# A change to a kernel

A Trainium2 kernel in raw Bass. Each change is traced through the code before it is run; then its result is given, and at the end why.

## The inputs

The reference program's inputs, by name, type and shape:

~~~text
x: float32 [1250, 768]
src: int32 [20000]
dst: int32 [20000]
edge_weight1: float32 [20000, 1]
L0_gnn_W_ah: float32 [768, 768]
L0_gnn_b_ah: float32 [768]
L0_gnn_W0: float32 [768, 768]
L0_gnn_a_src0: float32 [4, 192]
L0_gnn_a_dst0: float32 [4, 192]
L0_gnn_b0: float32 [768]
L0_gnn_W1: float32 [768, 768]
L0_gnn_a_src1: float32 [4, 192]
L0_gnn_a_dst1: float32 [4, 192]
L0_gnn_b1: float32 [768]
L0_gnn_W2: float32 [768, 768]
L0_gnn_a_src2: float32 [4, 192]
L0_gnn_a_dst2: float32 [4, 192]
L0_gnn_b2: float32 [768]
L0_gnn_W_out: float32 [2304, 768]
L0_gnn_b_out: float32 [768]
L0_mix_Wq: float32 [768, 768]
L0_mix_Wk: float32 [768, 768]
L0_mix_Wv: float32 [768, 768]
L0_mix_Wo: float32 [768, 768]
L0_mix_proj: float32 [256, 64]
L0_ffn_q_w: float32 [768, 768]
L0_ffn_q_b: float32 [768]
L0_ffn_k_w: float32 [768, 768]
L0_ffn_k_b: float32 [768]
L0_ffn_ao_w: float32 [768, 768]
L0_ffn_ao_b: float32 [768]
L0_ffn_recipe: float32 [96, 32]
L0_ffn_ctx_pat: float32 [96, 12]
L0_ffn_basis_emb: float32 [32, 768]
L0_ffn_basis_A: float32 [32, 768, 64]
L0_ffn_vout_w: float32 [64, 768]
L0_ffn_vout_b: float32 [768]
L0_ffn_up_w: float32 [768, 384]
L0_ffn_up_b: float32 [384]
L0_ffn_down_w: float32 [384, 768]
L0_ffn_down_b: float32 [768]
L0_ffn_n1_g: float32 [768]
L0_ffn_n1_b: float32 [768]
L0_ffn_n2_g: float32 [768]
L0_ffn_n2_b: float32 [768]
~~~

## The kernel

This version passes the check below. Parts that the changes do not touch are left out, as marked.

~~~python
from contextlib import ExitStack
import concourse.bass as bass
from concourse import mybir
F32 = mybir.dt.float32
I32 = mybir.dt.int32
U32 = mybir.dt.uint32
BF16 = mybir.dt.bfloat16
F32R = mybir.dt.float32r
ALU = mybir.AluOpType
ACT = mybir.ActivationFunctionType
AX = mybir.AxisListType
N, D = 1250, 768
# ... lines 13 to 33 left out
        self.eng, self.sem, self.n, self.i, self.per, self.start = eng, sem, 0, None, 0, 0
# ... lines 35 to 54 left out
def weight_view(w):
    return w.rearrange("(k p) n -> p k n", p=128)
# ... lines 57 to 73 left out
def front(nc, g):
    with ExitStack() as ctx:
        sb = lambda n, s, d=F32: ctx.enter_context(nc.sbuf_tensor(n, s, d))
        ps = lambda n, s: ctx.enter_context(nc.psum_tensor(n, s, F32))
        sem = g.sem
# ... lines 79 to 92 left out
        before = sb("fr_before", [T, T])
# ... lines 94 to 112 left out
        with nc.Block() as block:
            @block.sync
            def _(sp):
# ... lines 116 to 118 left out
                sp.dma_start(wv[:], weight_view(g.mix_Wv)).then_inc(wv_in, 16)
# ... lines 120 to 126 left out
            def _(e):
# ... lines 128 to 138 left out
                with e.Fori(0, NT // 2) as i:
                    for par in range(2):
# ... lines 141 to 147 left out
                        e.tensor_tensor(sl[:, par], stage[:, par], sh[:, par].bitcast(F32), ALU.subtract).then_inc(sl_ok, 1)
                        e.tensor_copy(g.xnT[:, :, bass.ds(n * T, T)], stage[:, par]).then_inc(xnT_ok, 1)
            @block.vector
            def _(e):
# ... lines 152 to 166 left out
                def pair(i):
                    for par in range(2):
                        n = i * 2 + par
                        e.wait_ge(tr_ok, n)
                        e.tensor_scalar(xn[:, par], x[:, n, :], mv[:, n, 0:1], rstd[:, bass.ds(n, 1)],
                                        ALU.subtract, ALU.mult).then_inc(xn_ok, 1)
                        if isinstance(n, int) and n == 1:
                            for k in range(KT):
                                e.wait_ge(wvh_ok, k + 1)
                                e.tensor_tensor(wvl[:, k], wv[:, k], wvh[:, k].bitcast(F32), ALU.subtract).then_inc(wvl_ok, 1)
# ... lines 177 to 194 left out
                seq.step(e.scalar_tensor_tensor(out=idxf[:], in0=key[:, 0:EB], scalar=spare[:], in1=first[:],
                                                op0=ALU.subtract, op1=ALU.mult))
                seq.step(e.tensor_scalar(g.edge_cell[:], idxf[:], spare[:], None, ALU.add))
            @block.scalar
            def _(e):
# ... lines 200 to 202 left out
                def values_out(n):
                    e.wait_ge(v_ok, n + 3)
                    e.activation(g.v[:, n, :].rearrange("p (c h d) -> p c h d", c=2, h=MP)[:, :, :, 0:DH],
                                 vps[0:T, :, 0:HALF].rearrange("p c (h d) -> p c h d", h=MP), ACT.Copy).then_inc(v_out, 1)
                def pair(i):
                    for par in range(2):
# ... lines 209 to 211 left out
                        e.activation(stage[:, par].rearrange("p (c k) t -> p c (k t)", c=2),
                                     tr[:, par, :, 0:3 * T], ACT.Copy).then_inc(st_ok, 1)
                        if is_first(n):
                            e.wait_ge(wv_in, 16)
                            for k in range(KT):
                                e.activation(wvh[:, k], wv[:, k], ACT.Copy).then_inc(wvh_ok, 1)
# ... lines 218 to 265 left out
def mix(nc, g, blocks):
# ... lines 267 to 269 left out
    with ExitStack() as ctx:
        sb = lambda n, s, d=F32: ctx.enter_context(nc.sbuf_tensor("mx_" + n, s, d))
        ps = lambda n, s: ctx.enter_context(nc.psum_tensor("mx_" + n, s, F32))
        sem = lambda n: g.sem("mx_" + n)
# ... lines 274 to 295 left out
        wk_in, wq_in, wo_in, pr_in = sem("wk_in"), sem("wq_in"), sem("wo_in"), sem("pr_in")
# ... lines 297 to 313 left out
        with nc.Block() as block:
            @block.sync
            def _(sp):
# ... lines 317 to 319 left out
                for w, dram, into, used in ((wk, g.mix_Wk, wk_in, None), (wq, g.mix_Wq, wq_in, None)):
                    sp.dma_start(w[:], weight_view(dram)[:, :, 0:128]).then_inc(into, 16)
                sp.dma_start(wo[:], weight_view(g.mix_Wo)).then_inc(wo_in, 16)
                with sp.Fori(1, MP) as m:
                    sp.wait_ge(klin, m)
                    sp.dma_start(wk[:], weight_view(g.mix_Wk)[:, :, bass.ds(m * 128, 128)]).then_inc(wk_in, 16)
                    sp.wait_ge(qlin, m)
                    sp.dma_start(wq[:], weight_view(g.mix_Wq)[:, :, bass.ds(m * 128, 128)]).then_inc(wq_in, 16)
# ... lines 328 to 342 left out
            def _(e):
# ... lines 344 to 431 left out
                e.wait_ge(wo_in, 16)
# ... lines 433 to 457 left out
            def _(e):
                def linear_out(m, which):
# ... lines 460 to 462 left out
                    e.activation(lin[:], LQ[:, 0:N], ACT.Copy, scale=NORM).then_inc(lin_ok, 1)
                def pair(m, last):
                    for t in range(NT):
                        e.wait_ge(kdd, m * NT + t + 1)
                        e.activation(kf[:, t], DD[0:T, (t + 1) % 2, :], ACT.Copy).then_inc(kf_ok, 1)
# ... lines 468 to 475 left out
                    for s in range(NT + 2):
# ... lines 477 to 484 left out
                        if t >= 0:
                            e.wait_ge(qtr, m * NT + t + 1)
                            e.wait_ge(out_ok, m * NT + max(t - 1, 0))
                            e.activation(qfT[:, t % 2].rearrange("p c t -> p (c t)"), TT[:, t % 2, 0:4 * T],
                                         ACT.Copy).then_inc(qfT_ok, 1)
# ... lines 490 to 493 left out
                e.wait_ge(wo_in, 16)
                e.wait_ge(cx_ok, 2 * MP)
                for k in range(KT):
                    e.activation(woh[:, k], wo[:, k], ACT.Copy).then_inc(woh_ok, 1)
                for t in range(NT):
# ... lines 499 to 501 left out
                    e.activation(sh[:, t % 2].rearrange("p (c k) t -> p c (k t)", c=2),
                                 LQ[:, 0:1024].rearrange("p (c n) -> p c n", c=2)[:, :, 0:3 * T], ACT.Copy).then_inc(ost, 1)
            @block.vector
            def _(e):
# ... lines 506 to 511 left out
                e.tensor_tensor(fl[:], fraw[:], fh[:].bitcast(F32), ALU.subtract).then_inc(pdone, 1)
# ... lines 513 to 516 left out
                def split(dst, m, which):
# ... lines 518 to 521 left out
                    for h in range(2):
                        e.tensor_tensor(dst[head[1 - h], h], lin[head[h]], dst[head[h], h].bitcast(F32), ALU.subtract).then_inc(sp_ok, 1)
                diag_of = lambda bank: DD[0:T, bank, 0:256].rearrange("p (t h r) -> p t h r", t=2, h=2)[:, :, :, 0]
                def pair(m, last):
# ... lines 526 to 540 left out
                    e.scalar_tensor_tensor(out=kbias[:], in0=dk[:], scalar=-1.0,
                                           in1=CO[0:T, 0:2].unsqueeze(1).to_broadcast([T, NT, 2]),
                                           op0=ALU.mult, op1=ALU.subtract).then_inc(kb_ok, 1)
# ... lines 544 to 553 left out
                    for s in range(NT + 3):
                        if s < NT:
# ... lines 556 to 559 left out
                            e.scalar_tensor_tensor(out=nb[:, s % 2], in0=qm[:, s % 2], scalar=-1.0, in1=dq[:, s],
                                                   op0=ALU.mult, op1=ALU.subtract).then_inc(nb_ok, 1)
# ... lines 562 to 578 left out
                for k in range(KT):
                    e.wait_ge(woh_ok, k + 1)
                    e.tensor_tensor(wol[:, k], wo[:, k], woh[:, k].bitcast(F32), ALU.subtract).then_inc(wol_ok, 1)
                def low(t):
                    e.wait_ge(ost, t + 1)
                    e.tensor_tensor(sl[:, t % 2].rearrange("p (c k) t -> p c (k t)", c=2),
                                    LQ[:, 0:1024].rearrange("p (c n) -> p c n", c=2)[:, :, 0:3 * T],
                                    sh[:, t % 2].rearrange("p (c k) t -> p c (k t)", c=2).bitcast(F32), ALU.subtract).then_inc(olo, 1)
                low(0)
                for t in range(NT):
                    if t + 1 < NT:
                        low(t + 1)
# ... lines 591 to 595 left out
def lift(nc, g):
    with ExitStack() as ctx:
        sb = lambda n, s, d=F32: ctx.enter_context(nc.sbuf_tensor("li_" + n, s, d))
        ps = lambda n, s: ctx.enter_context(nc.psum_tensor("li_" + n, s, F32))
        sem = lambda n: g.sem("li_" + n)
# ... lines 601 to 634 left out
        hi_ok, wl_ok, started = sem("hi_ok"), sem("wl_ok"), sem("started")
# ... lines 636 to 638 left out
        with nc.Block() as block:
            @block.sync
            def _(sp):
                sp.dma_start(bah[:], g.gnn_b_ah.rearrange("(k p) -> p k", p=128), allow_slow_non_contiguous=True).then_inc(b_in, 16)
                for p in range(2):
                    sp.dma_start(wa[:, p], weight_view(g.gnn_W_ah)[:, :, p * 128:(p + 1) * 128]).then_inc(wa_in[p], 16)
                for i in range(2):
                    sp.dma_start(w[:, i], weight_view(W[i])).then_inc(w_in[i], 16)
                for i in range(GL):
# ... lines 648 to 651 left out
                    if i == 1:
                        sp.wait_ge(watt_ok, 4)
                        sp.dma_start(w[:, 0], weight_view(W[2])).then_inc(w_in[0], 16)
# ... lines 655 to 672 left out
            def _(e):
                for k in range(2, KT):
                    e.wait_ge(x1_mm, k - 1)
                    e.dma_start(wa[:, k % 2], weight_view(g.gnn_W_ah)[:, :, k * 128:(k + 1) * 128]).then_inc(wa_in[2 + k % 2], 16)
                e.wait_ge(x1_ok, KT)
                for l in range(GL):
                    with e.Fori(0, NT // 2) as i:
                        for p in range(2):
# ... lines 681 to 686 left out
                            e.tensor_tensor(xl[:, p], x1T[:, :, cols], xs[:, p].bitcast(F32), ALU.subtract).then_inc(xs_ok, 1)
            @block.tensor
            def _(e):
# ... lines 690 to 721 left out
                for l, layer in enumerate(ORDER):
                    e.wait_ge(wl_ok, l + 1)
                    low = wlow[:, l % 2]
                    with e.Fori(0, NT // 2) as i:
                        for p in range(2):
# ... lines 727 to 730 left out
                            for c in range(2):
                                for k in range(KT):
                                    for x, y in ((xs, HIGH[l]), (xs, low), (xl, HIGH[l])):
# ... lines 734 to 743 left out
            def _(e):
# ... lines 745 to 749 left out
                e.activation(rows[:], A[0:2 * GI, 0:N], ACT.Copy).then_inc(rows_ok, 1)
                e.sem_inc(h_out, 1)
                def high(l):
                    e.wait_ge(w_in[l % 2], (32, 16, 48)[l])
                    e.activation(HIGH[l][:], w[:, l % 2], ACT.Copy).then_inc(hi_ok, 1)
                high(0)
                high(1)
                for l, layer, start, end in ((0, 2, 0, 5), (1, 1, 0, 3), (1, 1, 3, 5), (2, 0, 0, 5)):
                    if start > 0:
                        high(2)
                    with e.Fori(start, end) as i:
                        for p in range(2):
# ... lines 762 to 764 left out
                            e.activation(ho[:, p].rearrange("p (c n) -> p c n", c=2),
                                         (A, B)[p][0:T, 0:1024].rearrange("p (c n) -> p c n", c=2)[:, :, 0:HALF],
                                         ACT.Copy).then_inc(h_out, 1)
# ... lines 768 to 770 left out
                    if l == 0:
                        e.wait_ge(h_mm, NT + 1)
                        e.dma_start(w[:, 0], weight_view(W[0])).then_inc(w_in[0], 16)
# ... lines 774 to 776 left out
                for b, (t0, t1) in enumerate(((0, 4), (4, 8), (8, 10))):
                    ins = e.activation(rows[:, t0 * T:t1 * T], A[0:2 * GI, b * 512:b * 512 + (t1 - t0) * T], ACT.Copy)
                ins.then_inc(uvt_ok, 1)
            @block.vector
            def _(e):
                seq = Tally(e, dve)
                def low(l):
                    e.wait_ge(hi_ok, l + 1)
                    e.tensor_tensor(wlow[:, l % 2], w[:, l % 2], HIGH[l][:].bitcast(F32), ALU.subtract).then_inc(wl_ok, 1)
# ... lines 786 to 797 left out
                for s in range(NT + 1):
# ... lines 799 to 801 left out
                    if s > 0:
                        bank = (B, A)[(s - 1) % 2]
                        e.wait_ge(mt_mm, s)
                        for b, (d0, d1) in enumerate(((0, 4), (4, 8), (8, 10))):
# ... lines 806 to 809 left out
                    if s in (5, 7):
                        low((s - 5) // 2)
# ... lines 812 to 815 left out
                for i in range(GI):
                    if i == 7:
                        low(2)
# ... lines 819 to 829 left out
                seq.mark(e.tensor_tensor(uv[:, :, 0:GI], d_term, m1[:], ALU.subtract))
                seq.settle()
                e.scalar_tensor_tensor(out=uv[:, :, GI:2 * GI], in0=d_term, scalar=0.2, in1=m1[:], op0=ALU.mult,
                                       op1=ALU.subtract).then_inc(uv_ok, 1)
def graph(nc, g):
    RING = 4
    HC = GC + 1
    STEPS = 2 * NT
    LAST = GI // 2 - 1
    def over_pairs(e, pair):
        pair(0)
        with e.Fori(1, LAST) as i:
            pair(i)
        pair(LAST)
    first = lambda i: isinstance(i, int) and i == 0
    last = lambda i: isinstance(i, int) and i == LAST
    with ExitStack() as ctx:
        sb = lambda n, s, d=F32: ctx.enter_context(nc.sbuf_tensor("gr_" + n, s, d))
        ps = lambda n, s: ctx.enter_context(nc.psum_tensor("gr_" + n, s, F32))
        sem = lambda n: g.sem("gr_" + n)
        tile = lambda t: slice(t * T, (t + 1) * T)
        cnt = sb("cnt", [T, NT, N])
        ub, vb = sb("ub", [T, 2, N]), sb("vb", [T, 2, N])
        h = sb("h", [T, 2, NT, HC])
        ring = sb("ring", [T, RING, N])
        bias = sb("bias", [T, GI * GC])
# ... lines 856 to 861 stand in the diff
        den_ok, rec_ok, sc_ok, bi_ok = sem("den_ok"), sem("rec_ok"), sem("sc_ok"), sem("bi_ok")
        uv_in = [sem("uv_in0"), sem("uv_in1")]
        h_in = [sem("h_in0"), sem("h_in1")]
        sent = [sem("sent0"), sem("sent1")]
        ones_ok, loop_ok = sem("ones_ok"), sem("loop_ok")
        a_ok, t_ok, e_ok, p_ok, mm, acc_out, node_ok, dve = (
            sem(n) for n in ("a_ok", "t_ok", "e_ok", "p_ok", "mm", "acc_out", "node_ok", "dve"))
        with nc.Block() as block:
            @block.sync
            def _(sp):
                def fetch(n, p):
                    sp.dma_start(ub[:, p], g.uv[bass.ds(n, 1), :].rearrange("a n -> (a n)").partition_broadcast(T)).then_inc(uv_in[p], 16)
                    sp.dma_start(vb[:, p], g.uv[bass.ds(n + GI, 1), :].rearrange("a n -> (a n)").partition_broadcast(T)).then_inc(uv_in[p], 16)
                    sp.dma_start(h[:, p, :, 0:GC], g.h[bass.ds(n, 1)].rearrange("a (t p) c -> p (a t) c", p=T)).then_inc(h_in[p], 16)
                fetch(0, 0)
                for q in range(NT // 2):
                    sp.dma_start(cnt[:, 2 * q:2 * q + 2], g.table[2 * q * T * N:2 * (q + 1) * T * N].rearrange(
                        "(t p n) o -> p t (n o)", p=T, n=N)).then_inc(cnt_in[q], 16)
                for i, b in enumerate((g.gnn_b0, g.gnn_b1, g.gnn_b2)):
                    sp.dma_start(bias[:, i * D:(i + 1) * D], b.partition_broadcast(T)).then_inc(b_in, 16)
                fetch(1, 1)
                with sp.Fori(0, GI // 2 - 1) as i:
# ... lines 884 to 889 stand in the diff
                nodes = g.node.rearrange("(t p) (i c) -> p t i c", p=T, c=GC)
                e.wait_ge(b_in, 48)
                with e.Fori(0, GI // 2) as i:
                    for p in range(2):
                        n = i * 2 + p
                        e.wait_ge(sc_ok, n + 1)
                        e.tensor_tensor(node[:, p], node[:, p], bias[:, bass.ds(n * GC, GC)].unsqueeze(1).to_broadcast([T, NT, GC]),
                                        ALU.add).then_inc(bi_ok, 1)
                        e.wait_ge(bi_ok, n + 1)
                        e.sem_inc(started, 1)
                        e.tensor_scalar(node[:, p], node[:, p], 0.0, None, ALU.max).then_inc(node_ok, 1)
                        e.wait_ge(node_ok, n + 1)
                        e.sem_inc(started, 1)
                        e.dma_start(nodes[:, :, bass.ds(n, 1), :].rearrange("p t i c -> p t (i c)"), node[:, p]).then_inc(sent[p], 16)
                for s in sent:
                    e.wait_ge(s, 16 * GI // 2)
            @block.scalar
            def _(e):
                def sums(i, j):
                    p, s = j // NT, j % NT
                    if s == 0:
# ... lines 911 to 913 left out
                def take(n):
# ... lines 915 to 917 left out
                    for b in range(5):
                        e.activation(raw[:, 2 * b:2 * b + 2], acc[0:T, b].rearrange("p (d c) -> p d c", d=2)[:, :, 0:HC],
                                     ACT.Copy).then_inc(acc_out, 1)
# ... lines 921 to 937 left out
            def _(e):
# ... lines 939 to 942 left out
                def scale(n, p, turns):
                    e.wait_ge(acc_out, (n + 2) * 5)
                    e.tensor_scalar(den[:], raw[:, :, GC], 1e-16, None, ALU.add).then_inc(den_ok, 1)
# ... lines 946 to 950 left out
                    for d in range(NT):
                        ins = e.tensor_scalar(node[:, p, d], raw[:, d, 0:GC], rec[:, d:d + 1], None, ALU.mult)
# ... lines 953 to 975 left out
                        for s in (2 * q, 2 * q + 1):
                            e.tensor_tensor(cnt[:, s, tile(s)], cnt[:, s, tile(s)], g.ident[0:T, 0:T], ALU.add).then_inc(loop_ok, 1)
                i_is = lambda i, v: isinstance(i, int) and i == v
                loops(0)
                bound(0, 0)
                over_pairs(e, pair)
            @block.tensor
            def _(e):
                e.sem_inc(mm, RING)
                e.sem_inc(acc_out, 5)
                e.wait_ge(ones_ok, 1)
                with e.Fori(0, GI // 2) as i:
                    for j in range(STEPS):
                        p, s = j // NT, j % NT
                        e.wait_ge(p_ok, i * STEPS + j + 1)
                        if s == 0:
                            e.wait_ge(h_in[p], i * 16 + 16)
                        for d in range(NT):
                            if s == 0 and d % 2 == 0:
                                e.wait_ge(acc_out, (i * 2 + p) * 5 + d // 2 + 1)
                            ins = e.matmul(acc[0:T, d // 2, d % 2 * 256:d % 2 * 256 + HC], ring[:, j % RING, tile(d)],
# ... lines 997 to 1016 stand in the diff
        wh_ok, wl_ok, lo_ok = sem("wh_ok"), sem("wl_ok"), sem("lo_ok")
        stats_ok, started = sem("stats_ok"), sem("started")
        in_, sent = [sem("in0"), sem("in1")], [sem("sent0"), sem("sent1")]
        tr_mm, st_ok, mm, xm_ok, pre_ok, x_ok = (sem(n) for n in ("tr_mm", "st_ok", "mm", "xm_ok", "pre_ok", "x_ok"))
        with nc.Block() as block:
            @block.sync
            def _(sp):
# ... lines 1024 to 1035 stand in the diff
                        n, c = i * 2 + (u + 2) // 3, (u + 2) % 3
                        if not last or u < 4:
                            sp.wait_ge(tr_mm, i * 6 + u + 1)
                            third(n, c, u % 2)
                with sp.Fori(0, NT // 2 - 1) as i:
                    pair(i, False)
                pair(NT // 2 - 1, True)
            @block.gpsimd
            def _(e):
                def fetch(n, p):
                    rows = bass.ds(n * T, T)
                    e.dma_start(xt[:, p], g.x[rows, :]).then_inc(in_[p], 16)
                    e.dma_start(mt[:, p], g.mix_out[rows, :]).then_inc(in_[p], 16)
                def pair(i, last):
                    for p in range(2):
                        n = i * 2 + p
                        e.wait_ge(x_ok, n + 1)
                        e.sem_inc(started, 1)
                        e.dma_start(g.xj[bass.ds(n * T, T), :], g.y[:, n, :]).then_inc(sent[p], 16)
                        if not last:
                            fetch(n + 2, p)
# ... lines 1057 to 1064 left out
            def _(e):
# ... lines 1066 to 1072 left out
                def pair(i, last):
                    for u in range(6):
# ... lines 1075 to 1078 left out
                        if c == 0:
                            e.wait_ge(pre_ok, i * 2 + p)
                        for k in range(KT):
                            if k % KC == 0:
                                e.wait_ge(wl_ok, (c * KT + k) // KC + 1)
                            for hf in range(2):
                                for x, w in ((sh, wh), (sh, wl), (sl, wh)):
                                    ins = e.matmul(O[0:T, p, hf, 0:HALF], x[:, u % 2, k], w[:, c * KT + k, hf * HALF:(hf + 1) * HALF],
                                                   start=(c == 0 and k == 0 and x is sh and w is wh),
                                                   stop=(c == 2 and k == KT - 1 and x is sl))
                        ins.then_inc(mm, 1)
                e.sem_inc(pre_ok, 1)
                turn(0, 0)
                with e.Fori(0, NT // 2 - 1) as i:
                    pair(i, False)
                pair(NT // 2 - 1, True)
            @block.scalar
            def _(e):
                def high(i, u):
                    e.wait_ge(tr_mm, i * 6 + u + 1)
                    e.wait_ge(mm, i * 6 + max(u - 1, 0))
# ... lines 1100 to 1106 stand in the diff
                with e.Fori(1, NT // 2) as i:
                    for u in range(6):
                        high(i, u)
            @block.vector
            def _(e):
                def low(i, u):
                    e.wait_ge(st_ok, i * 6 + u + 1)
                    e.tensor_tensor(sl[:, u % 2].rearrange("p (b k) t -> p b (k t)", b=2), TR[:, u % 2, :, 0:3 * T],
                                    sh[:, u % 2].rearrange("p (b k) t -> p b (k t)", b=2).bitcast(F32), ALU.subtract).then_inc(lo_ok, 1)
                low(0, 0)
                for c in range(KO // KC):
                    e.wait_ge(wh_ok, c + 1)
                    e.tensor_tensor(wl[:, c * KC:(c + 1) * KC], raw[:, c % 2], wh[:, c * KC:(c + 1) * KC].bitcast(F32),
                                    ALU.subtract).then_inc(wl_ok, 1)
                e.wait_ge(b_in, 16)
                low(0, 1)
                def finish(n, p, i):
                    e.wait_ge(in_[p], i * 32 + 32)
                    e.tensor_tensor(xt[:, p], xt[:, p], mt[:, p], ALU.add).then_inc(xm_ok, 1)
                    e.wait_ge(mm, 3 * n + 3)
                    e.tensor_tensor(tmp[:, p].rearrange("p (c n) -> p c n", c=2), O[0:T, p, :, 0:HALF],
# ... lines 1128 to 1136 left out
                def pair(i, last):
                    for u in range(6):
                        if not last or u < 4:
                            low(i, u + 2)
# ... lines 1141 to 1146 left out
def route(nc, g):
# ... lines 1148 to 1154 left out
    with ExitStack() as ctx:
        sb = lambda n, s, d=F32: ctx.enter_context(nc.sbuf_tensor("ro_" + n, s, d))
        ps = lambda n, s: ctx.enter_context(nc.psum_tensor("ro_" + n, s, F32))
        sem = lambda n: g.sem("ro_" + n)
# ... lines 1159 to 1193 left out
        with nc.Block() as block:
# ... lines 1195 to 1216 left out
            def _(e):
                e.memset(ones[:], 1.0).then_inc(ones_ok, 1)
                e.memset(vs[:], 0.0).then_inc(ones_ok, 1)
                with e.Fori(0, NT // 2) as i:
                    for p in range(2):
# ... lines 1222 to 1226 left out
                        e.tensor_tensor(g.nTl[:, :, cols], stage[:, p], g.nTh[:, :, cols].bitcast(F32), ALU.subtract).then_inc(nT_ok, 1)
            @block.vector
            def _(e):
# ... lines 1230 to 1254 left out
                for t in range(NT):
                    e.tensor_scalar(g.y[:, t], g.y[:, t], mv[:, t, 0:1], rstd[:, t:t + 1], ALU.subtract, ALU.mult).then_inc(y_ok, 1)
# ... lines 1257 to 1260 left out
                def centre(n, p):
                    e.tensor_scalar(z[:, p], g.y[:, n, :], mv2[:, n, 0:1], rstd[:, bass.ds(n, 1)],
                                    ALU.subtract, ALU.mult).then_inc(z_ok, 1)
# ... lines 1264 to 1311 left out
            def _(e):
# ... lines 1313 to 1320 left out
                def pair(i):
                    for p in range(2):
# ... lines 1323 to 1330 left out
                        e.activation(selT[:], S2[0:NN, 0:T], ACT.Copy).then_inc(selT_ok, 1)
# ... lines 1332 to 1341 left out
                def turn_values(n):
                    e.wait_ge(vsT_mm, n + 1)
                    e.activation(vsT[:], S2[0:RANK, 128:128 + T], ACT.Copy).then_inc(vsT_ok, 1)
# ... lines 1345 to 1423 left out
def attend(nc, g):
    STEPS = 2 * NT
# ... lines 1426 to 1428 left out
    PW = 256
    with ExitStack() as ctx:
        sb = lambda n, s, d=F32: ctx.enter_context(nc.sbuf_tensor("at_" + n, s, d))
        ps = lambda n, s: ctx.enter_context(nc.psum_tensor("at_" + n, s, F32))
        sem = lambda n: g.sem("at_" + n)
        qw, wql = shared(nc, sb, ("at_qw", [128, KT, 128], F32), ("wql", [128, KT, 128], F32R))
        kw, wkl = shared(nc, sb, ("at_kw", [128, KT, 128], F32), ("wkl", [128, KT, 128], F32R))
        qb, kb = sb("qb", [128, KT]), sb("kb", [128, KT])
        wqh, wkh = sb("wqh", [128, KT, 128], F32R), sb("wkh", [128, KT, 128], F32R)
        qf = kf = sb("qkf", [128, N])
        qq, kh, kl = sb("qq", [128, 2, N], F32R), sb("kh", [128, 2, N], F32R), sb("kl", [128, 2, N], F32R)
        nmax, part, sums, rc = sb("nmax", [T, 2]), sb("part", [T, SLOTS, 3]), sb("sums", [T, SLOTS]), sb("rc", [T, SLOTS])
        A = sb("A", [T, 2, N])
        ph, pl = sb("ph", [T, 2, NT, PW], F32R), sb("pl", [T, 2, NT, PW], F32R)
        zeros = sb("zeros", [T, PW - 2 * T])
        vraw = sb("vraw", [T, NT, 128])
        vp = sb("vp", [T, NT, 2, 128], F32R)
        twice = sb("twice", [128, DH])
        ot = sb("ot", [128, 2, PW])
        S, O = ps("S", [128, 2, 3, 512]), ps("O", [128, 2, 512])
        b_in, qw_in, kw_in, ws_ok = sem("b_in"), sem("qw_in"), sem("kw_in"), sem("ws_ok")
# ... lines 1450 to 1455 stand in the diff
        s_mm, max_ok, exp_ok, tt_mm, at_v, at_a, av_mm, rc_ok, ao_ok = (
            sem(n) for n in ("s_mm", "max_ok", "exp_ok", "tt_mm", "at_v", "at_a", "av_mm", "rc_ok", "ao_ok"))
        def over_pairs(e, pair):
            with e.Fori(0, MP - 1) as m:
                pair(m, False)
            pair(MP - 1, True)
        def turned(dst, u, b):
            t0, t1 = BANK[b]
            return (dst[:, u // 2 % 2, t0:t1, u % 2 * T:(u % 2 + 1) * T],
                    S[0:T, u % 2, b, 0:(t1 - t0) * T].rearrange("p (t s) -> p t s", s=T))
        with nc.Block() as block:
            @block.sync
            def _(sp):
                sp.dma_start(qw[:], weight_view(g.ffn_q_w)[:, :, 0:128]).then_inc(qw_in, 16)
                sp.dma_start(kw[:], weight_view(g.ffn_k_w)[:, :, 0:128]).then_inc(kw_in, 16)
                for dst, v in ((qb, g.ffn_q_b), (kb, g.ffn_k_b)):
                    sp.dma_start(dst[:], v.rearrange("(k p) -> p k", p=128), allow_slow_non_contiguous=True).then_inc(b_in, 16)
                sp.dma_start(vraw[:], node_view(g.v_dram)[:, :, 0:128]).then_inc(v_in, 16)
                with sp.Fori(1, MP) as m:
                    sp.wait_ge(vp_ok, m * 4)
                    sp.dma_start(vraw[:], node_view(g.v_dram)[:, :, bass.ds(m * 128, 128)]).then_inc(v_in, 16)
                    sp.wait_ge(q_mm, m)
                    sp.wait_ge(k_mm, m)
                    sp.dma_start(qw[:], weight_view(g.ffn_q_w)[:, :, bass.ds(m * 128, 128)]).then_inc(qw_in, 16)
                    sp.dma_start(kw[:], weight_view(g.ffn_k_w)[:, :, bass.ds(m * 128, 128)]).then_inc(kw_in, 16)
            @block.gpsimd
            def _(e):
                def weights(m):
                    for w, into, high, low, used in ((qw, qw_in, wqh, wql, q_mm), (kw, kw_in, wkh, wkl, k_mm)):
                        e.wait_ge(into, m * 16 + 16)
                        e.wait_ge(used, m)
                        e.sem_inc(started, 1)
                        e.tensor_copy(high[:], w[:]).then_inc(ws_ok, 1)
                        e.wait_ge(ws_ok, m * 4 + (1 if w is qw else 3))
                        e.tensor_tensor(low[:], w[:], high[:].bitcast(F32), ALU.subtract).then_inc(ws_ok, 1)
                def values(m, h):
# ... lines 1492 to 1496 left out
                    e.wait_ge(vp_ok, m * 4 + 2 * h + 1)
                    e.tensor_tensor(vp[:, :, h, DH:128], vraw[:, :, halves[h]], vp[:, :, h, 0:DH].bitcast(F32), ALU.subtract).then_inc(vp_ok, 1)
                    e.wait_ge(vp_ok, m * 4 + 2 * h + 2)
                    e.sem_inc(started, 1)
                def pair(m, last):
                    e.wait_ge(kf_ok, m + 1)
                    e.sem_inc(started, 1)
                    e.tensor_copy(kh[halves[1], 1], kf[halves[1]]).then_inc(k1_ok, 1)
                    e.wait_ge(k1_ok, m * 4 + 1)
                    for h in (1, 0):
                        e.tensor_tensor(kl[halves[h], 1], kf[halves[1]], kh[halves[1], 1].bitcast(F32), ALU.subtract).then_inc(k1_ok, 1)
                        e.wait_ge(k1_ok, m * 4 + 3 - h)
                    e.sem_inc(started, 1)
                    e.tensor_copy(kh[halves[0], 1], kf[halves[1]]).then_inc(k1_ok, 1)
                    e.wait_ge(k1_ok, m * 4 + 4)
                    values(m, 1)
                    if not last:
                        weights(m + 1)
                        values(m + 1, 0)
                e.memset(zeros[:], 0.0).then_inc(z_ok, 1)
                e.tensor_copy(twice[0:DH], g.ident[0:DH, 0:DH]).then_inc(tw_ok, 1)
# ... lines 1518 to 1524 stand in the diff
            def _(e):
                def linear(high, low, slot, free=None):
                    for b in range(3):
                        if free is not None:
                            e.wait_ge(at_v, free + b + 1)
                        for k in range(KT):
                            cols = slice(b * CS, b * CS + CW)
                            for w, x in ((high, g.nTh), (high, g.nTl), (low, g.nTh)):
                                ins = e.matmul(S[:, slot, b, 0:CW], w[:, k], x[:, k, cols], start=(k == 0 and w is high and x is g.nTh),
                                               stop=(k == KT - 1 and w is low))
                    return ins
                def scores(u, free=None):
                    h = u // NT
                    q = qq[:, h, u % NT * T:(u % NT + 1) * T]
                    for b in range(3):
                        if free is not None:
                            e.wait_ge(at_v, free + b + 1)
                        cols = slice(b * CS, b * CS + CW)
                        e.matmul(S[0:T, u % 2, b, 0:CW], q, kh[:, h, cols], start=True, stop=False)
                        ins = e.matmul(S[0:T, u % 2, b, 0:CW], q, kl[:, h, cols], start=False, stop=True)
# ... lines 1545 to 1563 left out
                def pair(m, last):
# ... lines 1565 to 1569 left out
                    for u in range(STEPS):
                        for b in range(3):
                            e.wait_ge(exp_ok, 3 * (m * STEPS + u) + b + 1)
                            for t in range(*BANK[b]):
                                c = t - BANK[b][0]
                                ins = e.transpose(S[0:T, u % 2, b, c * T:(c + 1) * T], A[:, u % 2, t * T:(t + 1) * T], g.ident[0:T, 0:T])
                            ins.then_inc(tt_mm, 1)
                        if u >= 2:
                            values(m, u // 2 - 1, u % 2)
                        if u >= 4 and u % 2 == 0:
                            finals(m, u // 2 - 2)
                        free = 3 * (m * STEPS + u)
                        if u + 2 == NT:
                            e.wait_ge(k1_ok, 4 * m + 4)
                        if u + 2 < STEPS:
                            scores(u + 2, free)
                        elif not last:
                            high, low, done, c = ((wqh, wql, q_mm, 2), (wkh, wkl, k_mm, 4))[u + 2 - STEPS]
                            e.wait_ge(ws_ok, 4 * (m + 1) + c)
                            linear(high, low, u % 2, free).then_inc(done, 1)
                    for part in range(2):
                        values(m, NT - 1, part)
                    for gr in (NT - 2, NT - 1):
# ... lines 1593 to 1601 stand in the diff
            def _(e):
                def wide(out, slot, rows, fn, **kw):
                    e.activation(out[:, 0:3 * CS].rearrange("p (b n) -> p b n", b=3), S[rows, slot, :, 0:CS], fn, **kw)
                    return e.activation(out[:, 3 * CS:N], S[rows, slot, 2, CS:CW], fn, **kw)
                def queries(m):
                    e.wait_ge(q_mm, m + 1)
                    e.wait_ge(k1_ok, 4 * m)
                    e.wait_ge(k0v_ok, 3 * m)
                    wide(qf, 0, slice(0, 128), ACT.Identity, bias=qb[:, bass.ds(m, 1)], scale=DH ** -0.5).then_inc(qf_ok, 1)
                def keys(m):
                    e.wait_ge(k_mm, m + 1)
                    e.wait_ge(qs_ok, 4 * m + 4)
                    wide(kf, 1, slice(0, 128), ACT.Identity, bias=kb[:, bass.ds(m, 1)]).then_inc(kf_ok, 1)
                    e.wait_ge(kf_ok, m + 1)
                    e.activation(kh[halves[1], 0], kf[halves[0]], ACT.Copy).then_inc(k0a_ok, 1)
                def pair(m, last):
                    for s in range(STEPS + 1):
                        u = s - 1
                        if u >= 0:
                            if u % 2 == 0:
                                e.wait_ge(av_mm, m * NT + max(u // 2 - 1, 0))
                            for b in range(3):
                                e.wait_ge(tt_mm, 3 * (m * STEPS + u) + b + 1)
                                e.activation(*turned(ph, u, b), ACT.Copy).then_inc(at_a, 1)
                        if s < STEPS:
                            e.wait_ge(max_ok, m * STEPS + s + 1)
                            e.wait_ge(tt_mm, 3 * (m * STEPS + max(s - 1, 0)))
                            e.wait_ge(rc_ok, m * STEPS + max(s - 3, 0))
                            for b in range(3):
                                n = CW if b == 2 else CS
                                e.activation(A[:, s % 2, b * CS:b * CS + n], S[0:T, s % 2, b, 0:n], ACT.Exp,
                                             bias=nmax[:, s % 2:s % 2 + 1], accum_out=part[:, s % SLOTS, b:b + 1]).then_inc(exp_ok, 1)
                        if s == STEPS - 1 and not last:
# ... lines 1635 to 1640 stand in the diff
                over_pairs(e, pair)
            @block.vector
            def _(e):
                def queries(m):
                    e.wait_ge(qf_ok, m + 1)
                    for h in range(2):
                        e.tensor_copy(qq[halves[h], h], qf[halves[h]]).then_inc(qs_ok, 1)
                    e.wait_ge(qs_ok, 4 * m + 2)
                    for h in range(2):
                        e.tensor_tensor(qq[halves[1 - h], h], qf[halves[h]], qq[halves[h], h].bitcast(F32), ALU.subtract).then_inc(qs_ok, 1)
                def keys(m):
                    e.wait_ge(kf_ok, m + 1)
                    e.tensor_copy(kh[halves[0], 0], kf[halves[0]]).then_inc(k0v_ok, 1)
                    e.wait_ge(k0v_ok, 3 * m + 1)
                    for h in range(2):
                        e.tensor_tensor(kl[halves[h], 0], kf[halves[0]], kh[halves[0], 0].bitcast(F32), ALU.subtract).then_inc(k0v_ok, 1)
                def pair(m, last):
                    for s in range(STEPS + 4):
                        if s < STEPS:
                            e.wait_ge(s_mm, m * STEPS + s + 1)
                            e.tensor_reduce(nmax[:, s % 2:s % 2 + 1], S[0:T, s % 2, :, 0:CW], AX.XY, ALU.max,
                                            negate=True).then_inc(max_ok, 1)
                        u = s - 1
                        if 0 <= u < STEPS:
                            for b in range(3):
                                e.wait_ge(at_a, 3 * (m * STEPS + u) + b + 1)
                                out, transposed = turned(pl, u, b)
                                e.tensor_tensor(out, transposed, turned(ph, u, b)[0].bitcast(F32), ALU.subtract).then_inc(at_v, 1)
                            c = u % SLOTS
                            e.wait_ge(exp_ok, 3 * (m * STEPS + u) + 3)
                            e.tensor_reduce(sums[:, c:c + 1], part[:, c], AX.X, ALU.add).then_inc(sums_ok, 1)
                            e.wait_ge(sums_ok, m * STEPS + u + 1)
                            e.reciprocal(rc[:, c:c + 1], sums[:, c:c + 1]).then_inc(rc_ok, 1)
                        if s == STEPS and not last:
                            queries(m + 1)
                        if s == STEPS + 1 and not last:
                            keys(m + 1)
                        if s % 2 == 0 and s >= 4:
                            gr = s // 2 - 2
                            e.wait_ge(av_mm, m * NT + gr + 1)
                            e.tensor_copy(ot[:, gr % 2, 0:2 * T], O[:, 0, 0:2 * T]).then_inc(ot_ok, 1)
                        if s % 2 == 1 and s >= 5:
                            gr = s // 2 - 2
                            e.wait_ge(f_mm, m * NT + gr + 1)
                            for c in range(2):
                                u = 2 * gr + c
                                e.wait_ge(rc_ok, m * STEPS + u + 1)
# ... lines 1688 to 1693 stand in the diff
                        e.tensor_copy(x[:, p, :, 2 * T:PW], zeros[:].unsqueeze(1).to_broadcast([T, NT, PW - 2 * T])).then_inc(pad_ok, 1)
                e.tensor_scalar(qb[:], qb[:], DH ** -0.5, None, ALU.mult).then_inc(qb_ok, 1)
                queries(0)
                keys(0)
                over_pairs(e, pair)
def tail(nc, g):
    def over_tiles(e, pair):
        pair(0)
        with e.Fori(1, NT // 2 - 1) as i:
            pair(i)
        pair(NT // 2 - 1)
    inside = lambda n, least=0: not isinstance(n, int) or least <= n < NT
    with ExitStack() as ctx:
        sb = lambda n, s, d=F32: ctx.enter_context(nc.sbuf_tensor("ta_" + n, s, d))
        ps = lambda n, s: ctx.enter_context(nc.psum_tensor("ta_" + n, s, F32))
        sem = lambda n: g.sem("ta_" + n)
        wo, wu, wd = sb("wo", [128, KT, D]), sb("wu", [128, KT, FF]), sb("wd", [128, FJ, D])
        woh, wol = sb("woh", [128, KT, D], F32R), sb("wol", [128, KT, D], F32R)
        wdh, wdl = sb("wdh", [128, FJ, D], F32R), sb("wdl", [128, FJ, D], F32R)
        x2 = sb("x2", [T, NT, D])
        bo, bd = sb("bo", [T, D]), sb("bd", [T, D])
# ... lines 1715 to 1724 left out
        wo_in, w_in, b_in = [sem("wo_in0"), sem("wo_in1")], sem("w_in"), sem("b_in")
# ... lines 1726 to 1734 left out
        with nc.Block() as block:
            @block.sync
            def _(sp):
                for c in range(2):
                    ks = slice(c * KT // 2, (c + 1) * KT // 2)
                    sp.dma_start(wo[:, ks], weight_view(g.ffn_ao_w)[:, ks]).then_inc(wo_in[c], 16)
# ... lines 1741 to 1745 left out
                sp.dma_start(wd[:], weight_view(g.ffn_down_w)).then_inc(w_in, 16)
                sp.dma_start(wu[:], weight_view(g.ffn_up_w)).then_inc(w_in, 16)
# ... lines 1748 to 1764 left out
            def _(e):
                def pair(i):
                    for p in range(2):
# ... lines 1768 to 1775 left out
                        e.tensor_tensor(ul[:, p], uT[:, p], uh[:, p].bitcast(F32), ALU.subtract).then_inc(ul_ok, 1)
# ... lines 1777 to 1838 left out
            def _(e):
                def high(n):
# ... lines 1841 to 1843 left out
                    e.activation(staged(sh[:, n % 2]), TR[:, n % 2, :, 0:3 * T], ACT.Copy).then_inc(st_ok, 1)
                high(0)
                for k in range(KT):
                    e.wait_ge(wo_in[k // 3], 16)
                    e.activation(woh[:, k], wo[:, k], ACT.Copy).then_inc(woh_ok, 1)
                for n in range(1, NT):
                    high(n)
                    if n == 3:
                        e.wait_ge(w_in, 32)
                        e.activation(wdh[:], wd[:], ACT.Copy).then_inc(wdh_ok, 1)
# ... lines 1854 to 1878 left out
            def _(e):
                seq = Tally(e, dve)
                def low(n):
                    e.wait_ge(st_ok, n + 1)
                    e.tensor_tensor(staged(sl[:, n % 2]), TR[:, n % 2, :, 0:3 * T], staged(sh[:, n % 2]).bitcast(F32),
                                    ALU.subtract).then_inc(lo_ok, 1)
                low(0)
                for k in range(KT):
                    e.wait_ge(woh_ok, k + 1)
                    e.tensor_tensor(wol[:, k], wo[:, k], woh[:, k].bitcast(F32), ALU.subtract).then_inc(wol_ok, 1)
                low(1)
                e.wait_ge(b_in, 80)
                for n in range(NT):
                    p = n % 2
                    if n + 2 < NT:
                        low(n + 2)
# ... lines 1895 to 1903 left out
                    if n == 4:
                        e.wait_ge(wdh_ok, 1)
                        for j in range(FJ):
                            e.tensor_tensor(wdl[:, j], wd[:, j], wdh[:, j].bitcast(F32), ALU.subtract).then_inc(wdl_ok, 1)
# ... lines 1908 to 1914 left out
                def centre(n, p):
                    if inside(n - 2):
                        e.wait_ge(zt_mm, n - 1)
                    e.tensor_scalar(z[:, p], x2[:, n, :], mv[:, n, 0:1], rstd[:, bass.ds(n, 1)],
                                    ALU.subtract, ALU.mult).then_inc(z_ok, 1)
# ... lines 1920 to 1941 left out
def graph_transformer_layer(
# ... lines 1943 to 1960 left out
    gnn_W_out: bass.AP,
# ... lines 1962 to 1988 left out
):
# ... lines 1990 to 2007 left out
    g.gnn_W_out = gnn_W_out
# ... lines 2009 to 2043 left out
    g.sem = lambda n: nc.alloc_semaphore(name=n)
# ... lines 2045 to 2084 left out
~~~

## The check

Each version is built for the chip and then run in the instruction-level simulator with its race detector on. The run must end, and the outputs must be finite and agree with the reference within bounds. A version can fail by a data race, a semaphore race, a deadlock, NaN or inf, wrong values, a read of memory that it has not written, or a refusal by the build. The simulator fills memory that was never written with NaN and refuses most reads of bytes that still belong to an earlier tile. The race detector takes semaphore waits and drains, with what follows from them, as order. Queue order serves between TensorE's matmuls and transposes, except in the row-tile case below; on another engine it does not order a compute instruction's write after an earlier compute instruction's read, whatever the distance. It also counts as data races, when nothing orders them, two engines on one PSUM bank and 32-partition quadrant, reads included; two matmuls from different row tiles of one tiling mode into one bank and quadrant; and two Pool instructions in which different Q7 cores both read or both write the same 16 partitions, the cores being counted from each operand's start partition. A wait on an engine's compute instruction covers its earlier compute instructions. Most reads of SBUF or PSUM bytes last written under another tensor's name are refused, padding included.

## Change 1, to the kernel above

~~~diff
--- before.py
+++ after.py
@@ -856,6 +856,8 @@
         node = sb("node", [T, 2, NT, GC])
         raw = sb("raw", [T, NT, HC])
         den, rec = sb("den", [T, NT]), sb("rec", [T, NT])
+        wo_raw = first_weights(nc, sb)
+        wo_in = sem("wo_in")
         acc = ps("acc", [128, 5, 512])
         cnt_in, b_in = [sem(f"cnt_in{q}") for q in range(NT // 2)], sem("b_in")
         started = sem("started")
@@ -884,6 +886,8 @@
                     for p in range(2):
                         sp.wait_ge(mm, (i * 2 + (p + 1)) * NT + RING)
                         fetch(i * 2 + p + 2, p)
+                sp.dma_start(wo_raw[:].rearrange("p c k n -> p (c k) n"), weight_view(g.gnn_W_out)[:, 0:2 * KC]).then_inc(wo_in, 16)
+                sp.wait_ge(wo_in, 16)
             @block.gpsimd
             def _(e):
                 e.memset(h[:, :, :, GC:HC], 1.0).then_inc(ones_ok, 1)
@@ -997,20 +1001,24 @@
                                            h[:, p, s], start=(s == 0 and d % 2 == 0), stop=(s == NT - 1 and d % 2 == 1),
                                            skip_group_check=True)
                         ins.then_inc(mm, 1)
+KC = 3
+RAW_AT = 194 * 1024
+def first_weights(nc, sb):
+    sb("gap", [128, (RAW_AT - nc.sbuf_base) // 4])
+    return sb("first_weights", [128, 2, KC, D])
 def join(nc, g):
     KO = GL * KT
-    KC = 3
     with ExitStack() as ctx:
         sb = lambda n, s, d=F32: ctx.enter_context(nc.sbuf_tensor("jo_" + n, s, d))
         ps = lambda n, s: ctx.enter_context(nc.psum_tensor("jo_" + n, s, F32))
         sem = lambda n: g.sem("jo_" + n)
         wh, wl = sb("wh", [128, KO, D], F32R), sb("wl", [128, KO, D], F32R)
-        raw = sb("raw", [128, 2, KC, D])
         node = sb("node", [T, 2, D])
         xt, mt = sb("xt", [T, 2, D]), sb("mt", [T, 2, D])
         bias = sb("bias", [T, D])
         sh, sl = sb("sh", [128, 2, KT, T], F32R), sb("sl", [128, 2, KT, T], F32R)
         tmp = sb("tmp", [T, 2, D])
+        raw = first_weights(nc, sb)
         TR, O = ps("TR", [128, 2, 2, 512]), ps("O", [128, 2, 2, 512])
         raw_in, b_in = [sem("raw_in0"), sem("raw_in1")], sem("b_in")
         nd_in = [sem("nd_in0"), sem("nd_in1")]
@@ -1024,12 +1032,10 @@
                 def third(n, c, p):
                     sp.dma_start(node[:, p], g.node[bass.ds(n * T, T), c * D:(c + 1) * D]).then_inc(nd_in[p], 16)
                 third(0, 0, 0)
-                for c in range(KO // KC):
-                    if c >= 2:
-                        sp.wait_ge(wl_ok, c - 1)
+                third(0, 1, 1)
+                for c in range(2, KO // KC):
+                    sp.wait_ge(wl_ok, c - 1)
                     sp.dma_start(raw[:, c % 2], weight_view(g.gnn_W_out)[:, c * KC:(c + 1) * KC]).then_inc(raw_in[c % 2], 16)
-                    if c == 0:
-                        third(0, 1, 1)
                 sp.dma_start(bias[:], g.gnn_b_out.partition_broadcast(T)).then_inc(b_in, 16)
                 def pair(i, last):
                     for u in range(6):
@@ -1100,7 +1106,8 @@
                     e.activation(sh[:, u % 2].rearrange("p (b k) t -> p b (k t)", b=2), TR[:, u % 2, :, 0:3 * T], ACT.Copy).then_inc(st_ok, 1)
                 high(0, 0)
                 for c in range(KO // KC):
-                    e.wait_ge(raw_in[c % 2], 16 * (c // 2 + 1))
+                    if c >= 2:
+                        e.wait_ge(raw_in[c % 2], 16 * (c // 2))
                     e.activation(wh[:, c * KC:(c + 1) * KC], raw[:, c % 2], ACT.Copy).then_inc(wh_ok, 1)
                 for u in range(1, 6):
                     high(0, u)
@@ -1450,6 +1457,7 @@
         q_mm, k_mm, qf_ok, kf_ok, qb_ok = sem("q_mm"), sem("k_mm"), sem("qf_ok"), sem("kf_ok"), sem("qb_ok")
         qs_ok, k0v_ok, k0a_ok, k1_ok = sem("qs_ok"), sem("k0v_ok"), sem("k0a_ok"), sem("k1_ok")
         started = sem("started")
+        w0_ok = sem("w0_ok")
         z_ok, pad_ok, tw_ok, v_in, vp_ok, ot_ok, f_mm, sums_ok = (
             sem(n) for n in ("z_ok", "pad_ok", "tw_ok", "v_in", "vp_ok", "ot_ok", "f_mm", "sums_ok"))
         halves = [slice(0, DH), slice(DH, 128)]
@@ -1518,7 +1526,6 @@
                 e.wait_ge(tw_ok, 1)
                 e.tensor_copy(twice[DH:128], g.ident[DH:128, DH:128]).then_inc(tw_ok, 1)
                 e.wait_ge(tw_ok, 2)
-                weights(0)
                 values(0, 0)
                 over_pairs(e, pair)
             @block.tensor
@@ -1593,9 +1600,8 @@
                         finals(m, gr)
                 e.wait_ge(tw_ok, 2)
                 e.wait_ge(pad_ok, 4)
-                e.wait_ge(ws_ok, 2)
+                e.wait_ge(ws_ok, 4)
                 linear(wqh, wql, 0).then_inc(q_mm, 1)
-                e.wait_ge(ws_ok, 4)
                 linear(wkh, wkl, 1).then_inc(k_mm, 1)
                 over_pairs(e, pair)
             @block.scalar
@@ -1635,6 +1641,9 @@
                             queries(m + 1)
                     if not last:
                         keys(m + 1)
+                for into, high, raw in ((qw_in, wqh, qw), (kw_in, wkh, kw)):
+                    e.wait_ge(into, 16)
+                    e.activation(high[:], raw[:], ACT.Copy).then_inc(w0_ok, 1)
                 e.wait_ge(qb_ok, 1)
                 queries(0)
                 keys(0)
@@ -1688,6 +1697,9 @@
                                 e.tensor_scalar(g.ao[:, u % NT, bass.ds(m * 128 + u // NT * DH, DH)], O[0:T, 1, c * DH:(c + 1) * DH],
                                                 rc[:, u % SLOTS:u % SLOTS + 1], None, ALU.mult).then_inc(ao_ok, 1)
                 e.wait_ge(b_in, 32)
+                for i, (high, raw, low) in enumerate(((wqh, qw, wql), (wkh, kw, wkl))):
+                    e.wait_ge(w0_ok, i + 1)
+                    e.tensor_tensor(low[:], raw[:], high[:].bitcast(F32), ALU.subtract).then_inc(ws_ok, 2)
                 e.wait_ge(z_ok, 1)
                 for x in (ph, pl):
                     for p in range(2):
~~~

### Trace

1. The diff, hunk by hunk.
- `graph` allocations: adds `wo_raw = first_weights(nc, sb)` and the semaphore `wo_in`.
- `graph` sync queue: one DMA of `gnn_W_out` chunks `0:2 * KC` into `wo_raw`, then `sp.wait_ge(wo_in, 16)`.
- Module level: `KC = 3`, `RAW_AT = 194 * 1024`, and `first_weights`, which allocates `gap` and then a `[128, 2, KC, D]` tensor. In `join`, `raw` comes from `first_weights`, placed after `tmp`.
- `join` sync queue: the loads of `raw` for c = 0, 1 are removed, the loop starts at c = 2, and `third(0, 1, 1)` moves up.
- `join` scalar: the wait on `raw_in` is kept only for c >= 2, with value `16 * (c // 2)`.
- `attend`: new semaphore `w0_ok`.
- `attend` gpsimd: `weights(0)` removed.
- `attend` tensor: one wait `ws_ok >= 4` before both `linear` calls.
- `attend` scalar: copies `qw` to `wqh` and `kw` to `wkh`, each adding 1 to `w0_ok`.
- `attend` vector: writes `wql` and `wkl`, each adding 2 to `ws_ok`.

2. Shapes and space. D = 768 and `weight_view` uses p = 128, so KT = 6; the three biases `gnn_b0..2` give GL = 3, so KO = 18 and `KO // KC` = 6. The tensor holds 2 × 3 × 768 × 4 = 18,432 bytes per partition. It is meant to start at 198,656 and end at 217,088. The Trainium skill, "SBUF — State Buffer", gives 224 KiB active (229,376 bytes) with 16 KiB set aside for DMA descriptor scratch.
- If `RAW_AT` is an absolute address with the scratch below the allocations, 12,288 bytes remain.
- If the scratch lies at the top, the limit is about 208 KiB and the tensor overshoots by about 4 KiB.
The skill does not say where the scratch sits or what `nc.sbuf_base` holds, so a refusal for space is possible but not shown.

3. Is the gap positive? With N = 1250 and NT = 10, T = 125. GI = 12 is suggested by `bias` of `GI * GC` = 3 × 768 = 2304 columns; lines fixing GI and GC are left out, and GC = 192 is used only as an estimate.
- `graph`: `cnt` 50,000, `ub` and `vb` 20,000, `ring` 20,000, `bias` 9,216, `h` 15,440, `node` 15,360, `raw` 7,720, `den` and `rec` 80, about 137,800 bytes.
- `join`: `wh` and `wl` 2 × 55,296 = 110,592; `node`, `xt`, `mt`, `tmp` 4 × 6,144 = 24,576; `bias` 3,072; `sh` and `sl` 12,000; together 150,240.
That leaves 48,416 bytes below `RAW_AT` in `join` for the persistent `g` tensors and any scratch. Their allocations are left out, so the total cannot be formed. The passing version held another 18,432 bytes for `raw` in the same place.

4. The new DMA in `graph`. The destination `p (c k) n` is [128, 6, 768] and the source `[:, 0:2 * KC]` is [128, 6, 768], both fp32, so no cast is asked of the sync queue. `KC` is a module global, defined by the time `graph` is called. `wo_in` gets one increment of 16 and one wait for 16, so the wait has a single way to be met. No other engine in `graph` touches `wo_raw`. The DMA and its completion are sound within `graph`.

5. Who writes the bytes `join` reads first, and under which name? In `graph`, `sb` is `nc.sbuf_tensor("gr_" + n, s, d)`, so the DMA's destination is named `gr_first_weights`. It is entered on the `ExitStack` of `graph` and released when that stage ends. `join` allocates with `"jo_" + n`, so its `raw` is `jo_first_weights`, a different tensor. Running the scalar loop:
- c = 0: no wait, then `e.activation(wh[:, c * KC:(c + 1) * KC], raw[:, c % 2], ACT.Copy)` reads `raw[:, 0]`.
- c = 1: no wait, reads `raw[:, 1]`.
- c = 2: waits `raw_in[0] >= 16`, reads `raw[:, 0]`.
The only writer of `jo_first_weights` is the DMA in `for c in range(2, KO // KC)`. Its first trip waits `wl_ok >= 1`, which needs `wh_ok >= 1`, which is raised by the c = 0 activation itself. So the c = 0 read precedes every write under this name on every schedule. If both gaps land at `RAW_AT`, the bytes were last written as `gr_first_weights`, and the check refuses this read of bytes last written under another tensor's name. If the addresses differ, the bytes are unwritten or some earlier tensor's. Either way the read is of memory that `jo_first_weights` has not written.

6. Remaining `join` counts. The DMAs for c = 2, 3, 4, 5 bring `raw_in[0]` to 16 then 32 and `raw_in[1]` to 16 then 32. The scalar waits are 16, 16, 32, 32, which match. The DMA for c = 2 waits `wl_ok >= 1`, raised by the vector read of `raw[:, 0]`, which itself waited on `wh_ok >= 1`; both readers of the slot are done. For c = 5 the wait is `wl_ok >= 4`, the vector read of chunk 3 in the same slot 1. The DMA for c = 4 follows `wl_ok >= 3`, hence the scalar wait for 16 on `raw_in[0]`, so two loads never share that semaphore in flight. `third(0, 0, 0)` and `third(0, 1, 1)` use separate slots and separate `nd_in` semaphores.

7. `attend`, `ws_ok` counts. The vector adds 2 + 2 = 4, the value the tensor queue now waits for. Can Pool increments meet that wait first? `weights(1)` begins with `e.wait_ge(used, m)`, `q_mm >= 1`, raised after the tensor wait for 4. Its own waits, 5 and 7, and the tensor waits `4 * (m + 1) + c` = 6 and 8 at m = 0 keep their old meaning.

8. `attend`, data order. Scalar waits `qw_in >= 16` before reading `qw`; vector waits `w0_ok >= 1` before reading `qw` and `wqh`, and `w0_ok >= 2` for the keys. The reload of `qw` and `kw` waits `q_mm >= 1` and `k_mm >= 1`, both downstream of `ws_ok >= 4`. `shared` is left out; the subtraction it serves has the same operands as before on another engine, and ScalarE writing an F32R SBUF tile by Copy is a 4-byte SBUF write. No cycle appears: scalar copies need only DMAs and stand before `qb_ok`, and vector needs only `b_in` and `w0_ok`.

9. Removed waits. `weights(0)` carried waits on `qw_in`, `kw_in`, `ws_ok` and two increments of `started`. No printed line in `attend` waits on `started`; parts of `values` are left out. Pool's next work, `values(0, 0)`, touches `vraw` and `vp`, not the weights, and follows `e.wait_ge(tw_ok, 2)`.

10. Weighing. A space refusal (steps 2, 3) would come first, at build, but rests on unprinted allocator behaviour. The read in step 5 follows from printed lines, is certain on every schedule, and lies in `join`, ahead of `attend`, where no fault was found. The forecast is a refused read of `raw[:, 0]` at c = 0 in the scalar queue of `join`.

Verdict before the run: it reads memory that it has not written, or goes out of bounds (chance of passing: 4 in 100).

### Result

The version read memory that it had not written, or went out of bounds.

~~~text
RuntimeError: Attempt to read data for sbuf tensor jo_first_weights (id: 121) accessed memory that's potentially conflicting with
  - li_junk (line 598, 
~~~

## Trying a fix

Step 5 of the trace found this fault: the activation for c = 0 in `join` reads `jo_first_weights`, which nothing has written. The name `li_junk` is an older tenant of those bytes; the message is cut there, so `gr_first_weights` may follow. A repair must let `join` read through the handle that `graph` filled.

~~~diff
--- before.py
+++ after.py
@@ -857,5 +857,5 @@
         raw = sb("raw", [T, NT, HC])
         den, rec = sb("den", [T, NT]), sb("rec", [T, NT])
-        wo_raw = first_weights(nc, sb)
+        wo_raw = g.wo_raw = first_weights(nc, sb)
         wo_in = sem("wo_in")
         acc = ps("acc", [128, 5, 512])
@@ -1019,5 +1019,6 @@
         sh, sl = sb("sh", [128, 2, KT, T], F32R), sb("sl", [128, 2, KT, T], F32R)
         tmp = sb("tmp", [T, 2, D])
-        raw = first_weights(nc, sb)
+        first_weights(nc, sb)
+        raw = g.wo_raw
         TR, O = ps("TR", [128, 2, 2, 512]), ps("O", [128, 2, 2, 512])
         raw_in, b_in = [sem("raw_in0"), sem("raw_in1")], sem("b_in")
~~~

The DMA in `graph`, the later loads and all reads in `join` now use one tensor name, and the unchanged call of `first_weights` in `join` still reserves its own bytes from `RAW_AT`. Space totals and counts do not change. The risk is a handle used after its context has closed; `shared` likely does the same for `at_qw`, but its body is left out. A write between the stages, or a hidden fault in `attend`, would also show now. Chance of passing: 77 in 100.

The patched version passed the check.

The pass confirms that `join` may read the prefetched bytes through the handle that `graph` filled, though its context had closed. The patched version was not run on a chip. The prefetch is kept whole. The word "must" in the try is too strong: loading chunks 0 and 1 again in `join`, with the old waits, would also give these reads a writer under their own name, but it would give up the prefetch. The try guessed at the left-out body of `shared`, and the age of the named tenant is likely, not shown.

## Why change 1 failed

The deciding rule is the check's: most reads of SBUF or PSUM bytes last written under another tensor's name are refused, and this activation's read is one of them. Before the change, `join` loaded chunks 0 and 1 into its own `raw`, and the scalar queue waited on `raw_in` for both.

By the gap arithmetic, both tensors are meant to start at 194 × 1024 = 198,656 bytes.

The trace in hindsight. Step 5 decided it. One quote in step 7 is false: "`weights(1)` begins with `e.wait_ge(used, m)`". It begins with `e.wait_ge(into, m * 16 + 16)`; the wait on `used` comes second, still ahead of the first increment, so the conclusion holds. The run built, which settles the space doubt of steps 2 and 3: the tensor fits. Step 3 rested on an estimated GC = 192 and on left-out allocations, and steps 8 and 9 on left-out lines of `shared` and `values`; the patched version keeps those `attend` lines and passed.

To carry over. When a load is moved into an earlier stage so that a later stage finds the data in SBUF, check that the later stage reads through the same tensor handle the DMA wrote. A fresh allocation, even at the same address, has another name, and the checker refuses most reads through it of bytes that have not yet been written under that name.
